# Causal attention with layer norms and a quantized gated feed-forward network

A Trainium2 kernel in raw Bass for eight cores, and a series of changes to it. Each change is traced through the code, then its result is given.

`Prog` keeps one instruction list per engine. `P.op` appends an instruction and, if it signals a counter, returns a token, that counter with the count it will reach, and later instructions list such tokens as waits; `None` is skipped. A projection phase walks eight chunks of 512 tokens held in two `xt` buffers and fills `khat`, `vtok` and `qn`, while `stream_step` feeds in weight work. `attention()` is a generator over 4 × 4 blocks that computes scores in PSUM, exponentials into three `PT` buffers, and sums into `ps_den` and `ps_pv`, which `chain` divides into `outcT`. `ffn()` is a second generator that the main loop interleaves with it, taking PSUM banks from `wring`, to which `attention()` adds its own banks after its last block.

## The inputs

The reference program's inputs, by name, type and shape, before any split over the cores:

~~~text
L0_attn_x: float32 [4, 4096, 1024]
L0_attn_Wq: float32 [1024, 1024]
L0_attn_Wkv: float32 [1024, 128]
L0_attn_Wk: float32 [128, 512]
L0_attn_Wv: float32 [128, 512]
L0_attn_Wo: float32 [1024, 1024]
L0_attn_q_g: float32 [64]
L0_attn_k_g: float32 [32]
L0_ffn_w_gate: float32 [4096, 1024]
L0_ffn_w_up: float32 [4096, 1024]
L0_ffn_w_down: float32 [1024, 4096]
~~~

## The kernel

This version passes the check below. Parts that the changes do not touch are left out, as marked.

~~~python
import numpy as np
import concourse.bass as bass
import concourse.mybir as mybir
from contextlib import ExitStack
from concourse.bass_utils import run_bass_kernel_spmd
F32 = mybir.dt.float32
BF16 = mybir.dt.bfloat16
FP8 = mybir.dt.float8e4
AF = mybir.ActivationFunctionType
ALU = mybir.AluOpType
AX = mybir.AxisListType.X
MAGIC = float(np.float32(1.5 * 2 ** 23))
T = 4096
D = 1024
OWN = 2048
INNER = 4096
class Ctr:
    __slots__ = ("h", "v")
    def __init__(self, h):
        self.h = h
        self.v = 0
class Prog:
    ENGS = ("tensor", "vector", "scalar", "gpsimd", "sync")
    def __init__(self):
        self.q = {e: [] for e in self.ENGS}
        self.past = {e: {} for e in self.ENGS}
    def op(self, eng, fn, after=(), inc=None, n=1):
        need = {}
        for tok in after:
            if tok is None:
                continue
            c, v = tok
            if v > self.past[eng].get(id(c), 0) and v > need.get(id(c), (c, 0))[1]:
                need[id(c)] = (c, v)
        for k, (c, v) in need.items():
            self.past[eng][k] = v
        mark = None
        if inc is not None:
            inc.v += n
            mark = (inc, inc.v)
        self.q[eng].append((fn, [(c.h, v) for c, v in need.values()],
                            None if inc is None else (inc.h, n)))
        return mark
    def replay(self, blk):
        def runner(ops):
            def run(e):
                for fn, waits, inc in ops:
                    for h, v in waits:
                        e.wait_ge(h, v)
                    if fn is None:
                        continue
                    inst = fn(e)
                    if inc is not None:
                        inst.then_inc(inc[0], inc[1])
            return run
# ... lines 56 to 59 left out
class Ring:
    def __init__(self, bufs):
        self.bufs = list(bufs)
        self.free = [None] * len(self.bufs)
        self.held = [False] * len(self.bufs)
        self.i = 0
    def add(self, buf, tok):
        self.bufs.append(buf)
        self.free.append(tok)
        self.held.append(False)
    def take(self):
        for _ in self.bufs:
            k = self.i % len(self.bufs)
            self.i += 1
            if not self.held[k]:
                self.held[k] = True
                return k
        raise RuntimeError("no buffer is free")
    def give(self, k, tok):
        self.held[k] = False
        self.free[k] = tok
def build_nc():
    nc = bass.Bass("TRN2", target_bir_lowering=False)
    dx = nc.dram_tensor("xt", [8, 128, 4096], F32, kind="ExternalInput").ap()
    dxo = nc.dram_tensor("xo", [OWN, D], F32, kind="ExternalInput").ap()
    dwq = nc.dram_tensor("wq", [128, 8192], F32, kind="ExternalInput").ap()
    dwkv = nc.dram_tensor("wkv", [128, 1024], F32, kind="ExternalInput").ap()
    dwk = nc.dram_tensor("wk", [128, 512], F32, kind="ExternalInput").ap()
    dwv = nc.dram_tensor("wv", [128, 512], F32, kind="ExternalInput").ap()
    dwo = nc.dram_tensor("woef", [128, 4096], F32, kind="ExternalInput").ap()
    dwf = nc.dram_tensor("wffn", [24, 128, 4096], F32, kind="ExternalInput").ap()
    dgc = nc.dram_tensor("gcol", [128, 2], F32, kind="ExternalInput").ap()
    dgr = nc.dram_tensor("grow", [128, 64], F32, kind="ExternalInput").ap()
    dhf = nc.dram_tensor("hflag", [128, 1], F32, kind="ExternalInput").ap()
    dy = nc.dram_tensor("y", [OWN, D], F32, kind="ExternalOutput").ap()
    sW = nc.dram_tensor("scr_w", [24, 128, 1024], F32, kind="Internal").ap()
    sx1 = nc.dram_tensor("scr_x1", [OWN, D], F32, kind="Internal").ap()
    sxq = nc.dram_tensor("scr_xq", [OWN, D], BF16, kind="Internal").ap()
    P = Prog()
    es = ExitStack()
    with es:
        sem = lambda n: Ctr(es.enter_context(nc.semaphore(n)))
        cT, cA, cV, cG = sem("cT"), sem("cA"), sem("cV"), sem("cG")
        def pe(fn, after=(), sig=False):
            return P.op("tensor", fn, after, cT if sig else None)
        def act(fn, after=()):
            return P.op("scalar", fn, after, cA)
        def dve(fn, after=()):
            return P.op("vector", fn, after, cV)
        def pool(fn, after=()):
            return P.op("gpsimd", fn, after, cG)
        def dma(eng, out, in_, s, after=()):
            return P.op(eng, lambda e: e.dma_start(out=out, in_=in_), after, s, 16)
        def xpose(out, in_, s, after=()):
            return P.op("sync", lambda e: e.dma_start_transpose(out=out, in_=in_), after, s, 16)
        sb = lambda name, shape, dt: es.enter_context(nc.sbuf_tensor(name, shape, dt))
        psb = lambda name, shape, dt: es.enter_context(nc.psum_tensor(name, shape, dt))
# ... lines 117 to 145 left out
        R = sb("R", [128, 17408], F32)
        S = sb("S", [128, 8192], F32)
# ... lines 148 to 150 left out
        NW = 4
# ... lines 152 to 156 left out
        NF, KEEP = 6, 2
# ... lines 158 to 166 left out
        wq = S[:, 0:4096].bitcast(BF16)
        xt = [S[:, 4096:6144].bitcast(BF16), S[:, 6144:8192].bitcast(BF16)]
        xqT = [S[:, 1024 * k:1024 * k + 1024].bitcast(BF16) for k in range(2)]
        woef = S[:, 2048:4096].bitcast(BF16)
        r_t = [S[:, 4096:5120], sb("r_t1", [128, D], F32)[:]]
        n_t = S[:, 5120:6144]
        xq_t = S[:, 6144:6656].bitcast(BF16)
        outcT = S[:, 6656:7680].bitcast(BF16)
        dsb = S[:, 7680:8192]
        pvb = sb("pvb", [128, 512], F32)[:]
        att = ExitStack()
        es.enter_context(att)
        ab = lambda name, shape, dt: att.enter_context(nc.sbuf_tensor(name, shape, dt))
        khat = ab("khat", [128, 4 * T], BF16)
        vtok = ab("vtok", [128, 32 * 512], BF16)
        qn = ab("qn", [128, 4 * OWN], BF16)
        NPT = 3
        PT = [ab(f"PT{k}", [128, 2048], BF16) for k in range(NPT)]
        sq = [PT[0][:, 512 * k:512 * k + 512] for k in range(4)]
        lnb = [PT[1][:, 1024 * k:1024 * k + 1024].bitcast(F32) for k in range(2)]
        rsb = [PT[2][:, 1024 * k:1024 * k + 1024].bitcast(F32) for k in range(2)]
        qS, qW, qWo = sem("qS"), sem("qW"), sem("qWo")
        dma("sync", gcol[:], dgc, qS)
        dma("sync", grow[:], dgr, qS)
        t_small = dma("sync", hflag[:], dhf, qS)
        dma("gpsimd", wkv, dwkv, qW)
        dma("gpsimd", wk, dwk, qW)
        t_w = dma("gpsimd", wv, dwv, qW)
        pool(lambda e: e.memset(mhalf[:], -0.5))
        t_eps = pool(lambda e: e.memset(epsc[:], 1e-6))
        pool(lambda e: e.memset(onesf[:], 1.0))
        pool(lambda e: e.memset(ones32[:], 1.0))
        t = pool(lambda e: e.memset(tri[:], 1.0))
        pool(lambda e: e.affine_select(tri[:], tri[:], [[1, 128]], ALU.is_ge, 0.0,
                                       base=0, channel_multiplier=-1), [t])
        t = pool(lambda e: e.memset(bd32[:], 1.0))
        for j in range(4):
            t = pool(lambda e, j=j: e.affine_select(
                bd32[:, 32 * j:32 * j + 32], bd32[:, 32 * j:32 * j + 32], [[0, 32]],
                ALU.is_ge, 0.0, base=-32 * j, channel_multiplier=1), [t])
            t = pool(lambda e, j=j: e.affine_select(
                bd32[:, 32 * j:32 * j + 32], bd32[:, 32 * j:32 * j + 32], [[0, 32]],
                ALU.is_ge, 0.0, base=32 * j + 31, channel_multiplier=-1), [t])
        t_const = t
        t = dve(lambda e: e.scalar_tensor_tensor(gq[:], gcol[:, 0:1], 0.125, gcol[:, 1:2],
                                                 ALU.mult, ALU.mult), [t_small])
        t = dve(lambda e: e.tensor_mul(grow[:, 0:32], grow[:, 0:32], grow[:, 32:64]), [t_small])
        t = dve(lambda e: e.tensor_reduce(negM[:], grow[:, 0:32], AX, ALU.max,
                                          apply_absolute_value=True), [t])
        t_gq = dve(lambda e: e.tensor_scalar_mul(
            negM[:], negM[:], -1.01 * 0.125 * 8.0 * float(np.sqrt(32.0))), [t])
        qF = [sem(f"qF{k}") for k in range(NF)]
        qFo = [sem(f"qFo{k}") for k in range(3)]
        wring = Ring([w[:] for w in ps_w])
        def f0_items(wi):
            return ([("sum", wi, j) for j in range(16)]
                    + [("keep", wi, j) for j in range(16 - KEEP, 16)]
                    + [("quant", wi, j) for j in range(16 - KEEP)])
        fill = [it for wi in range(3) for it in f0_items(wi)]
        order = [("x", 0, 0), ("x", 0, 1)] + [("wq", q, 0) for q in range(4)]
        for c5 in range(8):
            n = (10, 5)[c5 % 2]
            order += fill[:n]
            fill = fill[n:]
        order += fill
        loads = [it for it in order if it[0] != "keep"]
        def src_of(it):
            kind, a, b = it
            if kind == "x":
                return dx[a][:, b * 2048:b * 2048 + 2048]
            if kind == "wq":
                return dwq[:, a * 2048:a * 2048 + 2048]
            return dwf[8 * a + b // 2][:, (b % 2) * 2048:(b % 2) * 2048 + 2048]
        t_x, t_wq = [None] * 8, None
        xt_free = [None, None]
        t_wready = [[] for _ in range(3)]
        slots = list(range(NF))
        slot_of, t_ld, s_free = {}, {}, [None] * NF
        t_fq = [None] * 3
        st = {"load": 0, "item": 0, "q": 0, "scl": None, "sum": [], "junk": None, "fb": None}
        outs = []
        def stream_prefetch():
            while st["load"] < len(loads) and slots:
                k = slots.pop(0)
                it = loads[st["load"]]
                t_ld[it] = dma("sync", fw[k], src_of(it), qF[k], [s_free[k]])
                slot_of[it] = k
                st["load"] += 1
        def stream_out(upto):
            while len(outs) > upto:
                outs.pop(0)()
        def stream_step():
# ... lines 259 to 311 left out
                def out(a=a, b=b, o=o, t=t):
                    t_fq[o] = dma("scalar", sW[8 * a + b // 2, :,
                                               (b % 2) * 512:(b % 2) * 512 + 512],
                                  fq4[o], qFo[o], [t])
                    t_wready[a].append(t_fq[o])
# ... lines 317 to 321 left out
            stream_prefetch()
        def stream_until(kind, a):
            while any(it[:2] == (kind, a) for it in order[st["item"]:]):
                stream_step()
        banks = Ring(sc4 + [ps_den[:], ps_pv[:]])
        def bank():
            k = banks.take()
            return k, banks.bufs[k]
        sq_free, n_sq = [None] * 4, [0]
        rs_free, n_rs = [None] * 2, [0]
        def squares(parts):
            res = []
            for (tt, pp) in parts:
                i = n_sq[0] % 4
                n_sq[0] += 1
                res.append((i, act(lambda e, i=i, pp=pp: e.activation(
                    sq[i], pp, AF.Square), [tt, sq_free[i]])))
            return res
        def inv_rms(t_sq, inv):
            b2, p2 = bank()
            for n, (i, tt) in enumerate(t_sq):
                t2 = pe(lambda e, i=i, n=n, p2=p2: e.matmul(
                    p2, bd32[:], sq[i], start=(n == 0), stop=(n == len(t_sq) - 1)),
                    [tt, banks.free[b2], t_const], n == len(t_sq) - 1)
            for i, tt in t_sq:
                sq_free[i] = t2
            k = n_rs[0] % 2
            n_rs[0] += 1
            t3 = act(lambda e, k=k, p2=p2: e.activation(
                lnb[k], p2, AF.Ln, bias=epsc[:, 0:1], scale=inv), [t2, t_eps])
            banks.give(b2, t3)
            t4 = act(lambda e, k=k: e.activation(rsb[k], lnb[k], AF.Exp, scale=-0.5),
                     [t3, rs_free[k]])
            return k, t4
        t_kv, t_last = [None] * 8, [None] * 8
        qXc = [sem("qXc0"), sem("qXc1")]
        def load_x(c5):
            t_x[c5] = dma("gpsimd", xt[c5 % 2], dx[c5], qXc[c5 % 2], [xt_free[c5 % 2]])
        def latent(c5):
            if c5 == 0:
                stream_until("x", 0)
            x, kb = xt[c5 % 2], kvT[c5 % 2]
            b, pb = bank()
            for c in range(8):
                t = pe(lambda e, c=c, x=x, pb=pb: e.matmul(
                    pb, wkv[:, c * 128:(c + 1) * 128], x[:, c * 512:(c + 1) * 512],
                    start=(c == 0), stop=(c == 7)),
                    [t_x[c5], t_w, banks.free[b]] if c == 0 else [], c == 7)
            t_kv[c5] = dve(lambda e, kb=kb, pb=pb: e.tensor_copy(kb, pb),
                           [t, t_last[c5 - 2] if c5 > 1 else None])
            banks.give(b, t_kv[c5])
            xt_free[c5 % 2] = t
        def queries(c5, gi):
            x = xt[c5 % 2]
            qs = []
            for half in range(2):
                b1, p1 = bank()
                cc = (2 * gi + half) * 128
                for c in range(8):
                    t1 = pe(lambda e, c=c, cc=cc, p1=p1: e.matmul(
                        p1, wq[:, c * D + cc:c * D + cc + 128],
                        x[:, c * 512:(c + 1) * 512], start=(c == 0), stop=(c == 7)),
                        [t_wq, t_x[c5], banks.free[b1]] if c == 0 else [], c == 7)
                qs.append((b1, p1, t1))
            xt_free[c5 % 2] = t1
            t_sq = squares([(q[2], q[1]) for q in qs])
            yield
            banks.give(qs[1][0], t_sq[1][1])
            k, t4 = inv_rms(t_sq, 1.0 / 64.0)
            yield
            co = (c5 // 2) * 2048 + gi * 512
            p1 = qs[0][1]
            rs_free[k] = ends["q"] = dve(lambda e: e.scalar_tensor_tensor(
                qn[:, co:co + 512], p1, gq[:, 0:1], rsb[k], ALU.mult, ALU.mult), [t4, t_gq])
            banks.give(qs[0][0], ends["q"])
        def keys_values(c5, hc):
            kb = kvT[c5 % 2]
            b1, p1 = bank()
            t1 = pe(lambda e: e.matmul(
                p1, wk[:, hc * 128:(hc + 1) * 128], kb, start=True, stop=True),
                [t_kv[c5], banks.free[b1]], True)
            t_sq = squares([(t1, p1)])
            b3, p3 = bank()
            t3 = t_last[c5] = pe(lambda e: e.matmul(
                p3, kb[:, hc * 128:(hc + 1) * 128], wv, start=True, stop=True),
                [banks.free[b3]], True)
            yield
            k, t4 = inv_rms(t_sq, 1.0 / 32.0)
            yield
            o = (4 * c5 + hc) * 512
            ends["v"] = act(lambda e: e.copy(vtok[:, o:o + 512], p3), [t3])
            banks.give(b3, ends["v"])
            co = hc * T + c5 * 512
            rs_free[k] = ends["k"] = dve(lambda e: e.tensor_mul(
                khat[:, co:co + 512], p1, rsb[k]), [t4])
            banks.give(b1, ends["k"])
        ends = {}
        old = None
        load_x(1)
        latent(0)
        stream_until("wq", 3)
        for c5 in range(8):
            jobs = [queries(c5, gi) for gi in range(4)] if c5 % 2 == 0 else []
            jobs += [keys_values(c5, hc) for hc in range(4)]
            for n, job in enumerate(jobs):
                next(job)
                if old:
                    next(old)
                stream_step()
                if n % 4 == 1:
                    stream_step()
                if old:
                    next(old, None)
                old = job
                if n == len(jobs) - 2 and c5 < 7:
                    latent(c5 + 1)
                if c5 < 6 and n == (4 if c5 % 2 == 0 else 0):
                    if c5 % 2 == 0:
                        load_x(c5 + 2)
                    elif c5 > 0:
                        load_x(c5 + 2)
        next(old)
        next(old, None)
        t_khat, t_v, t_q = ends["k"], ends["v"], ends["q"]
        t_proj = [t_khat, t_v, t_q, (cT, cT.v), (cA, cA.v)]
        t_wo = dma("gpsimd", woef, dwo, qWo, t_proj)
        PSr = ps_sc.rearrange("p (j n) -> p j n", j=4)
        PTr = [p.rearrange("p (j n) -> p j n", j=4) for p in PT]
        pt_free = [list(t_proj) for _ in range(NPT)]
        sc_free = [list(t_proj) for _ in range(2)]
        den_free = pv_free = t_proj
        qXo, qX1s, qXqs = [sem("qXo0"), sem("qXo1")], sem("qX1s"), sem("qXqs")
        t_xo = [None] * 16
        t_x1s = [None] * 16
        t_xqs = [None] * 16
        t_outc = [None] * 4
        r_free = [list(t_proj), []]
        wo_pend = []
        ln_stores = []
        def layernorm_stats(src, p):
            tt = []
            for hh in range(2):
                tt.append(dve(lambda e, hh=hh: e.bn_stats(
                    st6[:, 12 * p + 6 * hh:12 * p + 6 * hh + 6], src[hh][0]), [src[hh][1]]))
            t1 = dve(lambda e: e.bn_aggr(mv[:, 4 * p:4 * p + 2], st6[:, 12 * p:12 * p + 12]), tt)
            t2 = pool(lambda e: e.tensor_scalar(mv[:, 4 * p + 3:4 * p + 4],
                                                mv[:, 4 * p + 1:4 * p + 2], 1e-5, None,
                                                ALU.add), [t1])
            return pool(lambda e: e.tensor_tensor(mv[:, 4 * p + 2:4 * p + 3],
                                                  mv[:, 4 * p + 3:4 * p + 4], mhalf[:],
                                                  ALU.pow), [t2])
        def load_xo(ti):
            t_xo[ti] = dma("sync", r_t[ti % 2], dxo[ti * 128:ti * 128 + 128, :], qXo[ti % 2],
                           r_free[ti % 2])
        def wo_ln1(ti):
            i4 = ti % 4
            rt = r_t[ti % 2]
            state = {}
            def project(fh):
                flush()
                b = wring.take()
                for g in range(4):
                    t = pe(lambda e, g=g, b=b: e.matmul(
                        wring.bufs[b], outcT[:, g * 512 + i4 * 128:g * 512 + i4 * 128 + 128],
                        woef[:, g * D + fh * 512:g * D + fh * 512 + 512],
                        start=(g == 0), stop=(g == 3)),
                        [wring.free[b], t_wo] + t_outc if g == 0 else [], g == 3)
                t = dve(lambda e, b=b: e.tensor_add(
                    rt[:, fh * 512:fh * 512 + 512], wring.bufs[b],
                    rt[:, fh * 512:fh * 512 + 512]), [t, t_xo[ti]])
                wring.give(b, t)
                state[fh] = (rt[:, fh * 512:fh * 512 + 512], t)
            def norm1():
                t_rs = layernorm_stats([state[0], state[1]], 0)
                state["n"] = dve(lambda e: e.tensor_scalar(
                    rt, rt, mv[:, 0:1], mv[:, 2:3], ALU.subtract, ALU.mult), [t_rs])
            def quant():
                t = dve(lambda e: e.tensor_reduce(sm[:, 0:1], rt, AX, ALU.max,
                                                  apply_absolute_value=True), [state["n"]])
                t = dve(lambda e: e.tensor_scalar_max(xsA[:, ti:ti + 1], sm[:, 0:1], 1e-5), [t])
                t = dve(lambda e: e.reciprocal(sm[:, 1:2], xsA[:, ti:ti + 1]), [t])
                t = dve(lambda e: e.tensor_scalar_mul(sm[:, 2:3], sm[:, 1:2], 127.0), [t])
                t1 = dve(lambda e: e.tensor_scalar(n_t, rt, sm[:, 2:3], MAGIC,
                                                   ALU.mult, ALU.add), [t])
                t2 = dve(lambda e: e.tensor_scalar(xq_t, n_t, MAGIC, 127.0,
                                                   ALU.subtract, ALU.min),
                         [t1, t_xqs[ti - 1] if ti else None])
                state["q"] = t2
            def store():
                t_x1s[ti] = dma("sync", sx1[ti * 128:ti * 128 + 128, :], rt, qX1s, [state["n"]])
                t_xqs[ti] = dma("sync", sxq[ti * 128:ti * 128 + 128, :], xq_t, qXqs,
                                [state["q"]])
                r_free[ti % 2] = [t_x1s[ti]]
                if ti + 2 < 16:
                    load_xo(ti + 2)
                ln_done[0] = ti + 1
            return [lambda: project(0), lambda: project(1), norm1, quant, None, store]
        def wo_step(n):
            while wo_pend and n:
                n -= 1
                w = wo_pend.pop(0)
                if w:
                    w()
                if not wo_pend:
                    t_outc_free[0] = (cT, cT.v)
        def chain(gi, t_mm):
            nonlocal den_free, pv_free
            if gi == 0 and wo_pend:
                while in_down[0]:
                    next(ffn_it[0])
                wo_step(1000)
            o = outcT[:, gi * 512:gi * 512 + 512]
            last = t_outc[(gi + 3) % 4]
            t = dve(lambda e: e.tensor_scalar_max(dsb, ps_den[:], 1e-30), [t_mm, last])
            den_free = [t]
            t2 = dve(lambda e: e.tensor_copy(pvb, ps_pv[:]), [t_mm, last])
            pv_free = [t2]
            t = dve(lambda e: e.reciprocal(dsb, dsb), [t])
            t_outc[gi] = dve(lambda e: e.tensor_mul(o, pvb, dsb), [t, t2, t_outc_free[0]])
        t_outc_free = [None]
        def den_mms(sc, stc, smax, pp, dep):
            for j in range(4):
                pe(lambda e, j=j: e.matmul(
                    ps_den[32 * j:32 * j + 32, stc:512], ones32[:],
                    PT[pp][:, j * 512 + stc:j * 512 + 512], start=(sc == 0),
                    stop=(sc == smax - 1), skip_group_check=True, tile_position=(0, 32 * j)),
                    dep + (den_free if sc == 0 else []) if j == 0 else [])
        def pv_mms(gi, sc, stc, smax, pp):
            j0 = sc // 2
            vt = (2 * (j0 // 4) + sc % 2) * 4 + j0 % 4
            for j in range(4):
                h = vt * 512 + (4 * gi + j) * 32
                t = pe(lambda e, j=j, h=h: e.matmul(
                    ps_pv[32 * j:32 * j + 32, stc:512], vtok[:, h:h + 32],
                    PT[pp][:, j * 512 + stc:j * 512 + 512], start=(sc == 0),
                    stop=(sc == smax - 1), skip_group_check=True, tile_position=(0, 32 * j)),
                    pv_free if j == 0 and sc == 0 else [], j == 3)
            pt_free[pp] = [t]
            if sc == smax - 1:
                chain(gi, t)
        load_xo(0)
        load_xo(1)
        LAG = 2
        ln_done = [0]
        in_down = [False]
        att_over = [False]
        t_att_end = []
        def attention():
            pend = []
            n_step = 0
            for tc in range(4):
                for gi in range(4):
                    smax = 8 * tc + 8
                    for sc in range(smax):
                        j0 = sc // 2
                        stc = 128 * (j0 - 4 * tc) if sc >= 8 * tc else 0
                        pp = n_step % NPT
                        kc = gi * T + (j0 // 4) * 1024 + (sc % 2) * 512 + (j0 % 4) * 128
                        old = pend.pop(0) if len(pend) == LAG else None
                        t_sc = []
                        for j in range(4):
                            t = pe(lambda e, j=j, gi=gi, tc=tc, kc=kc, stc=stc: e.matmul(
                                ps_sc[:, j * 512 + stc:j * 512 + 512],
                                khat[32 * j:32 * j + 32, kc:kc + 128],
                                qn[32 * j:32 * j + 32, tc * 2048 + gi * 512 + stc:
                                   tc * 2048 + gi * 512 + 512],
                                start=True, stop=True, tile_position=(32 * j, 0)),
                                sc_free[j // 2] if j % 2 == 0 else [], j % 2 == 1)
                            if j % 2 == 1:
                                t_sc.append(t)
                                if j == 1 and old and not ffn_on[0]:
                                    den_mms(*old[0])
                        for hf in range(2):
                            t = act(lambda e, hf=hf, pp=pp, stc=stc: e.activation(
                                PTr[pp][:, 2 * hf:2 * hf + 2, stc:512],
                                PSr[:, 2 * hf:2 * hf + 2, stc:512], AF.Exp,
                                bias=negM[:, 0:1]),
                                [t_sc[hf], t_gq] + (pt_free[pp] if hf == 0 else []))
                            sc_free[hf] = [t]
                        if sc >= 8 * tc:
                            if sc % 2 == 0:
                                t = pool(lambda e, pp=pp, stc=stc: e.tensor_tensor(
                                    PTr[pp][:, :, stc:stc + 128], PTr[pp][:, :, stc:stc + 128],
                                    tri.rearrange("p (r n) -> p r n", r=1)
                                    .broadcast_to((128, 4, 128)), ALU.mult), [t, t_const])
                            else:
                                t = pool(lambda e, pp=pp, stc=stc: e.tensor_scalar(
                                    PTr[pp][:, :, stc:stc + 128], PTr[pp][:, :, stc:stc + 128],
                                    hflag[:, 0:1], None, ALU.mult), [t, t_small])
                        if ffn_on[0]:
                            yield 1
                            if old:
                                den_mms(*old[0])
                        if old:
                            pv_mms(*old[1])
                        pend.append(((sc, stc, smax, pp, [t]), (gi, sc, stc, smax, pp)))
                        n_step += 1
                        if sc >= 3 and not in_down[0]:
                            wo_step(2)
                        yield 1
                for ti in range(4 * tc, 4 * tc + 4):
                    wo_pend.extend(wo_ln1(ti))
            for a, b in pend:
                den_mms(*a)
                pv_mms(*b)
            for bk in sc4:
                wring.add(bk, (cA, cA.v))
            for bk in (ps_den[:], ps_pv[:]):
                wring.add(bk, (cV, cV.v))
            t_att_end.extend([(cT, cT.v), (cA, cA.v), (cV, cV.v), (cG, cG.v)])
            att.close()
            att_over[0] = True
            while wo_pend:
                wo_step(1)
                yield 3
        qWf = [sem(f"qWf{k}") for k in range(NW)]
        w_up = [s for io in range(8) for s in (io, 8 + io)]
        w_down = [16 + s for s in range(8)]
        wlist = (w_up + w_down) * 8
        t_wl = [None] * len(wlist)
        w_free = [[] for _ in range(NW)]
        nwl, nw = [0], [0]
        t_f0 = []
        qXt = [sem("qXt0"), sem("qXt1")]
        qX1 = [sem("qX1a"), sem("qX1b")]
        qY = [sem("qYa"), sem("qYb")]
        qH = [sem("qH0"), sem("qH1")]
        tg_free, hm_free, hq_free = [None] * 2, [None] * 2, [None] * 2
        xqT_free = [None, None]
# ... lines 651 to 654 left out
        def flush():
            while post:
                post.pop(0)()
        def load_w(upto):
            while nwl[0] < min(upto, len(wlist)):
                n = nwl[0]
                k = n % NW
                t_wl[n] = dma("sync", wbuf4[k], sW[wlist[n]], qWf[k], w_free[k])
                nwl[0] += 1
        class HSet:
            def __init__(self, h, e, sems):
                self.h = h
                self.hqT = [e, h[0][:, 0:2048].bitcast(BF16)]
                self.x1 = [h[1][:, 2048 + 1024 * i:3072 + 1024 * i] for i in range(2)]
                self.free = [[], []]
                self.x1_free = [[], []]
                self.e_free = []
# ... lines 672 to 687 left out
        t_in = [None] * 9
        def try_prologue(u):
            if u < 8 and t_in[u] is None and ln_done[0] >= 2 * u + 2:
                prologue(u)
            return u < 8 and t_in[u] is not None
# ... lines 693 to 726 left out
                            def silu(k=k, b=b, tt=tt):
                                tg_free[k] = dve(
                                    lambda e: e.scalar_tensor_tensor(
                                        tg[k], tg[k], 1.0, wring.bufs[b], ALU.add, ALU.mult),
                                    [tt])
                                wring.give(b, tg_free[k])
# ... lines 733 to 736 left out
                    def rest(k=k, bu=bu, tu=tu, i=i, io=io):
                        hh = hs.h[i][:, io * 512:io * 512 + 512]
                        x1f = hs.x1_free[io // 2 - 2] if i == 1 and io >= 4 else []
                        t3 = dve(lambda e: e.tensor_mul(hh, tg[k], wring.bufs[bu]),
                                 [tg_free[k], tu] + hs.free[i] + x1f)
                        tg_free[k] = t3
                        wring.give(bu, t3)
                        p = 16 * (u % 2)
                        t_am.append(dve(lambda e: e.tensor_reduce(
                            am[:, p + 8 * i + io:p + 8 * i + io + 1], hh, AX, ALU.max,
                            apply_absolute_value=True), [t3]))
# ... lines 748 to 756 left out
        def quant_parts(u, hs, t_am):
            p = 16 * (u % 2)
            f = lambda c: fs[:, p + 2 * c:p + 2 * c + 2]
            sl = slice(2 * u, 2 * u + 2)
            out = {"T": [[None] * 4, [None] * 4]}
            def scales():
                t = dve(lambda e: e.tensor_reduce(
                    f(0), am[:, p:p + 16].rearrange("p (i n) -> p i n", i=2), AX, ALU.max), t_am)
                t = dve(lambda e: e.tensor_mul(f(1), f(0), xsC[:, sl]), [t])
                t = dve(lambda e: e.tensor_scalar_max(f(1), f(1), 1e-5), [t])
                t1 = dve(lambda e: e.reciprocal(f(2), f(1)), [t])
                out["r"] = dve(lambda e: e.scalar_tensor_tensor(
                    f(3), f(2), 127.0, xsC[:, sl], ALU.mult, ALU.mult), [t1])
                out["s"] = dve(lambda e: e.tensor_scalar(
                    f(4), f(1), swb[:, 2:3], 1.0 / 127.0, ALU.mult, ALU.mult), [t1])
            def part(q, i):
                kq = n_q[0] % 2
                n_q[0] += 1
                for hh in range(2):
                    cs = q * 1024 + hh * 512
                    t1 = pool(lambda e, cs=cs, hh=hh: e.tensor_scalar(
                        hm[hh], hs.h[i][:, cs:cs + 512], fs[:, p + 6 + i:p + 7 + i], MAGIC,
                        ALU.mult, ALU.add), [out["r"], hm_free[hh]])
                    t2 = dve(lambda e, kq=kq, hh=hh: e.tensor_scalar(
                        hq[kq][:, hh * 512:hh * 512 + 512], hm[hh], MAGIC, 127.0,
                        ALU.subtract, ALU.min), [t1, hq_free[kq]])
                    hm_free[hh] = t2
                hq_free[kq] = out["T"][i][q] = xpose(
                    hs.hqT[i][:, q * 1024:(q + 1) * 1024].rearrange("p (c n) -> p c n", c=8),
                    hq[kq], qH[kq], [t2, t1] + (hs.e_free if i == 0 else []))
                if q == 3:
                    hs.free[i] = [t1]
            parts = [lambda q=q, i=i: part(q, i) for q in range(4) for i in range(2)]
            first = parts[0]
            parts[0] = lambda: (scales(), first())
            return parts, out
        def x1_load(u, hs):
            ts = []
            for i in range(2):
                ti = 2 * u + i
                ts.append(dma("sync", hs.x1[i], sx1[ti * 128:ti * 128 + 128, :], qX1[i],
                              hs.free[1] + [t_x1s[ti]]))
            return ts
        def down(u, hs, out, between=()):
            between = list(between)
            while wo_pend and not att_over[0]:
                yield None
            flush()
            in_down[0] = True
            t_x1 = [None, None]
            t_r2 = [[None, None], [None, None]]
            for fh in range(2):
                acc = [wring.take(), wring.take()]
                for kk in range(4):
                    load_w(nw[0] + NW)
                    kw, tw = nw[0] % NW, t_wl[nw[0]]
                    nw[0] += 1
                    if fh == 0:
                        for _ in range(2):
                            if between:
                                between.pop(0)()
                    if fh == 0 and kk == 3:
                        t_x1 = x1_load(u, hs)
                    for i in range(2):
                        b = acc[i]
                        for c in range(8):
                            ic = kk * 8 + c
                            t = pe(lambda e, c=c, ic=ic, b=b, kw=kw, i=i: e.matmul(
                                wring.bufs[b], hs.hqT[i][:, ic * 128:ic * 128 + 128],
                                wbuf[kw][:, c * 512:(c + 1) * 512],
                                start=(ic == 0), stop=(ic == 31)),
# ... lines 828 to 832 left out
                                    def evict(b=b, i=i, fh=fh, t=t):
                                        hf = hs.x1[i][:, fh * 512:fh * 512 + 512]
                                        t2 = dve(lambda e: e.scalar_tensor_tensor(
                                            hf, wring.bufs[b],
                                            fs[:, 16 * (u % 2) + 8 + i:16 * (u % 2) + 9 + i], hf,
                                            ALU.mult, ALU.add), [t, t_x1[i], out["s"]])
                                        wring.give(b, t2)
                                        t_r2[i][fh] = t2
# ... lines 841 to 854 left out
                def store():
                    ty = dma("sync", dy[ti * 128:ti * 128 + 128, :], hs.x1[i], qY[i], [t])
                    hs.x1_free[i] = [ty]
                    t_y.append(ty)
# ... lines 859 to 863 left out
        def put_stores():
            while later:
                later.pop(0)()
# ... lines 867 to 869 left out
        def ffn():
            u = 0
            t_f0.extend(t_wready[0] + t_wready[1] + t_wready[2])
            t_f0.extend([(cV, cV.v), (cG, cG.v)])
            for k in range(NW):
                w_free[k] = list(t_f0)
            setA.free = [list(t_f0), list(t_f0)]
            setA.e_free = list(t_f0)
            tg_free[:] = hm_free[:] = [(cV, cV.v)] * 2
            hq_free[:] = [(cV, cV.v)] * 2
            t = dve(lambda e: e.scalar_tensor_tensor(swgu[:], swb[:, 0:1], 0.5, swb[:, 1:2],
                                                     ALU.mult, ALU.mult), t_f0)
            t_f0.append(t)
            load_w(NW)
            while u < 8 and not att_over[0]:
                while not try_prologue(u):
                    yield None
                t_am = yield from up(u, setA)
                parts, out = quant_parts(u, setA, t_am)
                for p in parts[:2]:
                    p()
                yield -16
                yield from down(u, setA, out, parts[2:])
                u += 1
            if u == 8:
                return
            hB = [sb("hB0", [128, 4096], F32), sb("hB1", [128, 4096], F32)]
            setB = HSet([hB[0][:], hB[1][:]], sb("hBE", [128, 4096], BF16)[:], None)
            setB.free = [list(t_att_end), list(t_att_end)]
            setB.e_free = list(t_att_end)
            wlist[nw[0]:] = w_up + (w_up + w_down) * (7 - u) + w_down
            sets = [setB, setA]
            last = None
            for v in range(u, 8):
                hs = sets[(v - u) % 2]
                while not try_prologue(v):
                    yield None
                between = []
                if last is not None:
                    between, out = quant_parts(last[0], last[1], last[2])
                t_am = yield from up(v, hs, between)
                if last is not None:
                    yield from down(last[0], last[1], out)
                last = (v, hs, t_am)
            parts, out = quant_parts(last[0], last[1], last[2])
            for p in parts[:2]:
                p()
            yield from down(last[0], last[1], out, parts[2:])
            put_stores()
        ffn_on = [False]
        ffn_it = [None]
        RATE = 7.0
        credit = 0.0
        n_part = 0
        for part in attention():
            n_part += 1
            if st["item"] < len(order):
                if n_part % 3 != 0 or n_part > 32:
                    stream_step()
                if st["item"] >= len(order):
                    stream_out(0)
            elif ffn_it[0] is None:
                ffn_it[0] = ffn()
                ffn_on[0] = True
            if ffn_it[0] is not None:
                credit += RATE / 2.0 * part
                while credit > 0:
                    y = next(ffn_it[0], None)
                    if y is None:
                        credit = 0.0
                        break
                    credit = credit - y if y >= 0 else y
        while st["item"] < len(order):
            stream_step()
        stream_out(0)
        if ffn_it[0] is None:
            ffn_it[0] = ffn()
        for _ in ffn_it[0]:
            pass
        P.op("sync", None, t_y)
        with nc.Block() as blk:
            P.replay(blk)
    return nc
_NC_CACHE = None
def _get_nc():
    global _NC_CACHE
    if _NC_CACHE is None:
        _NC_CACHE = build_nc()
    return _NC_CACHE
def kernel(L0_attn_x, L0_attn_Wq, L0_attn_Wkv, L0_attn_Wk, L0_attn_Wv, L0_attn_Wo,
# ... lines 960 to 974 left out
    gcol = np.ascontiguousarray(np.stack([np.tile(qg, 4), np.tile(kg, 4)], axis=1))
    grow = np.ascontiguousarray(np.tile(np.concatenate([qg, kg])[None, :], (128, 1)))
# ... lines 977 to 1003 left out
~~~

## The check

Each version is built for the chip and then run in the instruction-level simulator with its race detector on. The run must end, and the outputs must be finite and agree with the reference within bounds. A version can fail by a data race (a PSUM bank conflict among them), a semaphore race, a deadlock, NaN or inf, wrong values, a read of memory that it has not written, or a refusal by the build. The simulator fills memory that was never written with NaN and refuses most reads of bytes that still belong to an earlier tile.

## Change 1, to the kernel above

~~~diff
--- before.py
+++ after.py
@@ -918,13 +918,13 @@
             put_stores()
         ffn_on = [False]
         ffn_it = [None]
-        RATE = 7.0
+        RATE = 6.0
         credit = 0.0
         n_part = 0
-        for part in attention():
+        for _ in attention():
             n_part += 1
             if st["item"] < len(order):
-                if n_part % 3 != 0 or n_part > 32:
+                if n_part % 3 != 0:
                     stream_step()
                 if st["item"] >= len(order):
                     stream_out(0)
@@ -932,7 +932,7 @@
                 ffn_it[0] = ffn()
                 ffn_on[0] = True
             if ffn_it[0] is not None:
-                credit += RATE / 2.0 * part
+                credit += RATE / 2.0
                 while credit > 0:
                     y = next(ffn_it[0], None)
                     if y is None:
@@ -942,6 +942,8 @@
         while st["item"] < len(order):
             stream_step()
         stream_out(0)
+        att_over[0] = True
+        att.close()
         if ffn_it[0] is None:
             ffn_it[0] = ffn()
         for _ in ffn_it[0]:
~~~

The change lowers `RATE`, ignores the weight `attention()` yields, drops the `n_part > 32` clause, and repeats `att_over[0] = True` and `att.close()` after the loop. Two things are to be checked: whether `att.close()` releases `khat`, `vtok`, `qn` and `PT` only once and after their last use is queued, and whether at the new pace every wait in `ffn()` names a token whose producer can run first.

`khat`, `vtok`, `qn` and the three `PT` buffers are entered on the `ExitStack` named `att`. `attention()` queues the `den_mms` and `pv_mms` left in `pend`, records four engine counts in `t_att_end`, and only then calls `att.close()`. The main loop drives the generator to its end, so the repeated call meets a stack whose callbacks are already popped and frees nothing. Buffers that `setB` places in those bytes are guarded by `setB.free` and `setB.e_free`, which carry `t_att_end`.

`P.op` makes a token only while it appends the producer, and a pair such as `(cT, cT.v)` reads a count already queued, so every wait names instructions appended earlier. The earliest unfinished instruction thus stands at the head of its queue with its counts reached, and no circle can form at `RATE` 6.0 or another pace.

A token still `None` would be the remaining danger. `ffn()` is created after `st["item"]` reaches `len(order)` and `stream_out(0)` has run. `try_prologue(u)` requires `ln_done[0] >= 2 * u + 2`, and `store` sets `t_x1s[ti]` before it raises `ln_done[0]`. Nor can `project` meet the banks that `down` holds: it calls `flush()` before `wring.take()`, and until `att_over[0]` is set `wo_step` is called only while `in_down[0]` is clear.

Verdict: it passes the check.

Result: the version passed the check.

## Change 2, to the kernel above

~~~diff
--- before.py
+++ after.py
@@ -531,10 +531,9 @@
                     next(ffn_it[0])
                 wo_step(1000)
             o = outcT[:, gi * 512:gi * 512 + 512]
-            last = t_outc[(gi + 3) % 4]
-            t = dve(lambda e: e.tensor_scalar_max(dsb, ps_den[:], 1e-30), [t_mm, last])
+            t = dve(lambda e: e.tensor_scalar_max(dsb, ps_den[:], 1e-30), [t_mm])
             den_free = [t]
-            t2 = dve(lambda e: e.tensor_copy(pvb, ps_pv[:]), [t_mm, last])
+            t2 = dve(lambda e: e.tensor_copy(pvb, ps_pv[:]), [t_mm])
             pv_free = [t2]
             t = dve(lambda e: e.reciprocal(dsb, dsb), [t])
             t_outc[gi] = dve(lambda e: e.tensor_mul(o, pvb, dsb), [t, t2, t_outc_free[0]])
~~~

The change removes the wait on `last`, the preceding call's `t_outc` token, from the two operations in `chain` that write `dsb` and `pvb`. Two things are to be checked: whether the preceding `tensor_mul` has finished reading `dsb` before `tensor_scalar_max` writes it, and whether that same `tensor_mul` has finished reading `pvb` before `tensor_copy` writes it.

Each `chain` call queues four vector operations: `tensor_scalar_max` into `dsb`, `tensor_copy` into `pvb`, `reciprocal` on `dsb`, and `tensor_mul` reading both. Let their `cV` counts be v to v + 3. Take gi = 0 and then gi = 1 at tc = 0, where `wo_pend` is still empty. The second `tensor_scalar_max` now waits for `t_mm`, a `cT` count. The matmuls behind `t_mm` waited for `den_free`, count v, and `pv_free`, count v + 1. The vector queue itself waited for v + 2, the `reciprocal`, in front of the first `tensor_mul`. These waits stop one short of v + 3, the `tensor_mul` that reads `dsb`.

Queue order does not fill the gap: the Trainium skill's VectorE page calls the drain between two operations a start-to-start gap and not a data-visibility fence. The write of `dsb` is unordered against that read.

`pvb` has the same fault, since `tensor_copy` also waits for `t_mm` alone while `tensor_mul` at v + 3 reads `pvb`. It stands behind `tensor_scalar_max` in the queue, so the race on `dsb` is met first.

Verdict: it fails with a data race.

Result: the version failed with a data race.

~~~text
RaceCondition: Single-core race (core 0)
WRITE(S) without proper synchronization with prior op READ(S) which is DVE instruction #155, but this WRITE is only synchronized with DVE instructions through #154.
Prior Instruction I-9420 : DVE TensorTensor out=[dt.bfloat16@S_set+13312:[[16384, 128], [1, 512]]] in=[dt.float32@pvb_set:[[512, 128], [1, 512]], dt.float32@S_set+7680:[[8192, 128], [1, 512]]] op=AluOpType.mult  update:S[cV]++1
Current Instruction I-9426 : DVE TensorScalarPtr out=[dt.float32@S_set+7680:[[8192, 128], [1, 512]]] in=[dt.float32@ps_den_set:[[512, 128], [1, 512]], 0.000000000000000000000000000001] op0=AluOpType.max reverse0=False op1=AluOpType.bypass reverse1=False apply_transpose=False is_tensor_scalar_addr=False is_scalar_tensor_tensor=False is_tensor_tensor_scan=False negate_second_output=False  update:S[cV]++1
~~~

## Change 3, to the kernel above

~~~diff
--- before.py
+++ after.py
@@ -893,17 +893,20 @@
                 u += 1
             if u == 8:
                 return
+            t_end = [(cT, cT.v), (cA, cA.v), (cV, cV.v), (cG, cG.v)]
             hB = [sb("hB0", [128, 4096], F32), sb("hB1", [128, 4096], F32)]
             setB = HSet([hB[0][:], hB[1][:]], sb("hBE", [128, 4096], BF16)[:], None)
-            setB.free = [list(t_att_end), list(t_att_end)]
-            setB.e_free = list(t_att_end)
+            setB.free = [list(t_end), list(t_end)]
+            setB.e_free = list(t_end)
+            for bk in sc4 + [ps_den[:], ps_pv[:]]:
+                wring.add(bk, t_end[2])
+            P.op("tensor", None, t_end)
             wlist[nw[0]:] = w_up + (w_up + w_down) * (7 - u) + w_down
             sets = [setB, setA]
             last = None
             for v in range(u, 8):
                 hs = sets[(v - u) % 2]
-                while not try_prologue(v):
-                    yield None
+                try_prologue(v)
                 between = []
                 if last is not None:
                     between, out = quant_parts(last[0], last[1], last[2])
~~~

The change makes `ffn()` take its own `t_end` tokens for `setB`, add the score, `ps_den` and `ps_pv` banks to `wring`, queue a tensor-engine wait, and call `try_prologue(v)` once per `v`. Two things are to be checked: whether each PSUM bank has a single entry in `wring`, and whether `prologue(v)` has been queued for every `v` before `up` uses its results.

After its last block `attention()` adds `sc4`, `ps_den` and `ps_pv` to `wring` and sets `att_over[0] = True`. `ffn()` gets past its first loop with u below 8 only when that flag is set, and then adds the same six banks again. `Ring` keeps `free` and `held` per entry, so `ps_pv` now has two independent entries. After the tensor wait on `t_end`, `up` takes `ps_pv` through one of them; `silu` reads it after the pass that fills `tg[k]`, which stands in lines left out, and `wring.give(b, tg_free[k])` records that on this entry alone. The other entry still carries an older vector count, so a matmul taking it overwrites `ps_pv` with nothing ordering it after the reads made through the first. The Trainium skill's PSUM page makes two engines on one bank and quadrant a collision.

The single `try_prologue(v)` is a second fault: it queues nothing while `ln_done[0]` is below `2 * v + 2`. `chain` drains `wo_pend` at tc = 3, so `ln_done[0]` is at least 12 and every v up to 5 passes; only 6 and 7 are exposed. The doubled entries are in use from the first `up` after they are added.

Verdict: it fails with a data race.

Result: the version failed with a data race.

~~~text
PsumBankConflict: PSUM bank conflict (core 0): PE WRITE(ps_pv) and the earlier Activation READ(ps_pv) both use PSUM bank 5, partitions 0-31, and nothing orders them: the earlier instruction is Activation instruction #991 and engine PE is only synchronized with Activation instructions through #990. Two engines may not access one 2048-byte PSUM bank within the same 32-partition quadrant at the same time, reads included and whether or not their bytes overlap (here partitions 0-127 on Activation and 0-127 on PE): the bank is one single-ported RAM per partition and the hardware does not arbitrate. On trn2 the NEFF runs to completion and NRT reports TRAINIUM_NC_ERROR_TYPE_PSUM_COLLISION (NRT_EXEC_COMPLETED_WITH_ERR, code 1004), a colliding read can return corrupted data and a colliding Activation or DVE write is mostly dropped; measured for every pairing of a PE write, an Activation read or write and a DVE read or write in one block, clean across quadrants and across banks. Order the two with a semaphore wait, or put them on different banks. (neuron-cc's scheduler fences such pairs, in a pass concourse does not run; Tile serializes the accesses to each PSUM bank.)
[cut]
~~~
